# A change to a kernel

A Trainium2 kernel in raw Bass. Each change is traced through the code before it is run; then its result is given, and at the end why.

## The inputs

From the reference program:

~~~python
kernel_name = 'mk_adaln_ffn_d2_seqx_r4_22bd80'
~~~

The reference program's inputs, by name, type and shape:

~~~text
x: float32 [32, 64, 1024]
itok_B_0_15: int32 [32]
itok_B_3_7: int32 [32]
L0_cond_weights: float32 [16, 64, 64]
L0_ffn_lora_A: float32 [8, 16, 1024]
L0_ffn_lora_B: float32 [8, 1024, 16]
L0_ffn_W: float32 [1024, 1024]
L0_ffn_bias: float32 [1024]
L0_ffn_lora_weights: float32 [8]
L1_cond_A: float32 [8, 1024, 16]
L1_cond_B: float32 [8, 16, 1024]
L1_ffn_gate_codes: int32 [2752, 1024]
L1_ffn_gate_scales: float32 [2752, 16]
L1_ffn_up_codes: int32 [2752, 1024]
L1_ffn_up_scales: float32 [2752, 16]
L1_ffn_down_codes: int32 [1024, 2752]
L1_ffn_down_scales: float32 [1024, 43]
~~~

## The kernel

This version passes the check below. Parts that the changes do not touch are left out, as marked.

~~~python
from contextlib import ExitStack
import numpy as np
import concourse.bass as bass
from concourse import mybir
F32 = mybir.dt.float32
F32R = mybir.dt.float32r
I32 = mybir.dt.int32
ALU = mybir.AluOpType
ACT = mybir.ActivationFunctionType
ds = bass.ds
NF4 = [-1.0, -0.6961928009986877, -0.5250730514526367, -0.39491748809814453, -0.28444138169288635,
       -0.18477343022833234, -0.09105003625154495, 0.0, 0.07958029955625534, 0.16093020141124725,
       0.24611230194568634, 0.33791524171829224, 0.44070982933044434, 0.5626170039176941,
       0.7229568362236023, 1.0]
MID = 8
UPPER = [(0.08134990185499191, 0.07958029955625534), (0.0918029248714447, 0.06250645220279694),
         (0.12190713733434677, -0.046918708831071854), (0.2770431339740753, -0.9393019676208496)]
LOWER = [(0.09105003625154495, 0.09105003625154495), (0.09966794401407242, 0.11423040181398392),
         (0.1301555186510086, 0.2558600902557373), (0.30380719900131226, 1.430457592010498)]
LINES = [UPPER[0], UPPER[1], LOWER[0], LOWER[1], UPPER[2], LOWER[2], UPPER[3], LOWER[3]]
NLINES = len(LINES)
COMBOS = 7
def check_lines():
    for code, level in enumerate(NF4):
        at = [np.float32(np.float64(code - MID) * m + c) for m, c in UPPER + LOWER]
        up, low = max(0.0, *at[:4]), min(0.0, *at[4:])
        assert np.float32(up + low) == np.float32(level)
def adaln_ffn(nc, x, cond_id, adapter_id, cond_w, lora_a, lora_b, w0, bias0, lora_w, ad_a, ad_b,
              gate_codes, gate_scales, up_codes, up_scales, down_codes, down_scales, out):
    check_lines()
    SAMPLES, CH, D = x.shape
    P = 128
    ROWS = SAMPLES * CH
    NT = ROWS // P
    PER = P // CH
    DC = D // P
    HALF = 512
    NCOND = cond_w.shape[0]
    NAD, RANK, _ = ad_b.shape
    NR = NAD * RANK
    LORA_SCALE = 32 / lora_a.shape[1]
    HID = gate_codes.shape[0]
    BLK = D // gate_scales.shape[1]
    SB = gate_scales.shape[1]
    DSB = down_scales.shape[1]
    CHUNKS = HID // P
    REM = HID - CHUNKS * P
    G = 3
    GROUPS = CHUNKS // G
    NB = ROWS // HALF
    TPB = HALF // P
    ITER_A = 7
    UPI = 2 * CHUNKS // ITER_A
    TAIL_U = 2 * CHUNKS
    REST_U = TAIL_U + 1
    DOWN_U = REST_U + 1
    UNITS = DOWN_U + CHUNKS
    assert NR == P and 2 * REM == P and GROUPS * G == CHUNKS and ITER_A * UPI == TAIL_U
    assert UPI == 6 and NT == 2 * ITER_A + 2 and GROUPS % 2 == 1 and BLK == 64 and RANK == 16
    RING = 4
    x_rows = x.rearrange("s c d -> (s c) d")
    out_rows = out.rearrange("s c d -> (s c) d")
    x1_dram = nc.dram_tensor("x1_scratch", [ROWS, D], F32, kind="Internal").ap()
    ga_hi_dram = nc.dram_tensor("ga_hi_scratch", [CHUNKS + 1, P, 2 * P], F32, kind="Internal").ap()
    ga_lo_dram = nc.dram_tensor("ga_lo_scratch", [CHUNKS + 1, P, 2 * P], F32, kind="Internal").ap()
    with ExitStack() as ctx:
        def sb(name, shape, dt, where=ctx):
            return where.enter_context(nc.sbuf_tensor(name, shape, dt))
        def sem(name):
            return ctx.enter_context(nc.semaphore(name))
        ident = sb("ident", [P, P], F32)
        mid = sb("mid", [P, 1], I32)
        one = sb("one", [P, 1], F32)
# ... lines 74 to 123 left out
        ps_y = ctx.enter_context(nc.psum_tensor("ps_y", [P, D], F32))
        ps_z = ctx.enter_context(nc.psum_tensor("ps_z", [P, D], F32))
        ps_t = ctx.enter_context(nc.psum_tensor("ps_t", [P, D], F32))
        ps_g = ctx.enter_context(nc.psum_tensor("ps_g", [P, HALF], F32))
        ps_u = ctx.enter_context(nc.psum_tensor("ps_u", [P, HALF], F32))
# ... lines 129 to 145 left out
        consts_ready = sem("consts_ready")
# ... lines 147 to 171 left out
        y_lo_ready = sem("y_lo_ready")
        z_mm = sem("z_mm")
        xb_ready = sem("xb_ready")
        x1_ready = sem("x1_ready")
# ... lines 176 to 190 left out
        REST = -1
        def loads_of(pair, par, behind_tail=False):
            return 16 * (pair + 1 + (behind_tail and par == 0))
        def chunk_no(g, b, k):
            return b if is_rest(g) else NB * (1 + G * g) + G * b + k
        def is_rest(g):
            return isinstance(g, int) and g == REST
        def next_chunk(g, b, k, last):
            if k < 0 or k >= G or (b == NB - 1 and last):
                return None
            if b == NB - 1:
                return (0 if is_rest(g) else g + 1), 0, k
            return (g, b + 1, k) if k == 0 or not is_rest(g) else None
        def chunk_slot(g, b, k):
            return b % 2 if is_rest(g) else (G * b + k) % 2
        def next_units(g):
            return DOWN_U if is_rest(g) else DOWN_U + G * (g + 1)
        def wait(eng, semaphore, count):
            if not isinstance(count, int) or count > 0:
                eng.wait_ge(semaphore, count)
        block = ctx.enter_context(nc.Block())
        @block.sync
        def _(sp):
            def load_x(tile, slot):
                if not isinstance(tile, int) or tile > 1:
                    sp.wait_ge(y_mm, tile - 1)
                    sp.wait_ge(xb_ready, tile - 1)
                sp.dma_start(xs[:, slot, :], x_rows[ds(tile * P, P), :]).then_inc(x_in[slot], 16)
            def load_gu(n, par, chunk):
                wait(sp, lines, NLINES * (n - 1))
                sp.dma_start(codes[:, par, :], (up_codes if par else gate_codes)[ds(chunk * P, P), :]
                             ).then_inc(codes_in[par], 16)
            def load_down(n, par, col, width):
                sp.wait_ge(lines, NLINES * (n - 1))
                sp.dma_start(codes[:, par, :].rearrange("p (t i) -> p t i", t=DC)[:, :, 0:width],
                             down_codes.rearrange("(t p) i -> p t i", p=P)[:, :, ds(col, width)]
                             ).then_inc(codes_in[par], 16)
            def store_x1(tile):
                sp.wait_ge(x1_ready, tile + 1)
                sp.dma_start(x1_dram[ds(tile * P, P), :], x1s[:, :]).then_inc(x1_out, 16)
            def store_ga(chunk):
                sp.wait_ge(ga_split, chunk + 1)
                for src, dst in ((ga_hi, ga_hi_dram), (ga_lo, ga_lo_dram)):
                    sp.dma_start(dst[ds(chunk, 1), :, :].rearrange("a p n -> p a n"),
                                 src[:, :].bitcast(F32).rearrange("p (a n) -> p a n", a=1)
                                 ).then_inc(ga_out, 16)
            load_gu(0, 0, 0)
            sp.dma_start(cond_ids[:, :], cond_id.rearrange("(a s) -> a s", a=1)).then_inc(ids_in, 16)
            load_x(0, 0)
            load_x(1, 1)
            load_gu(1, 1, 0)
            sp.wait_ge(ids_in, 16)
            sp.wait_ge(bd_zeroed, 1)
            with sp.Fori(0, NT) as m:
                for half in range(PER):
                    cid = sp.value_load(cond_ids[0:1, ds(PER * m + half, 1)], min_val=0, max_val=NCOND - 1)
                    sp.dma_start(cond_bd[half * CH:(half + 1) * CH, ds(m, 1), half * CH:(half + 1) * CH],
                                 cond_w[ds(cid, 1), :, :].rearrange("a c e -> c a e")).then_inc(bd_in, 16)
            def iteration(i, last):
                for s in range(UPI):
                    n = UPI * i + s + 2
                    if not last or s < UPI - 2:
                        load_gu(n, s % 2, G * i + s // 2 + 1)
                    elif s == UPI - 2:
                        sp.wait_ge(lines, NLINES * (n - 1))
                        for half, src in enumerate((gate_codes, up_codes)):
                            sp.dma_start(codes[half * REM:(half + 1) * REM, 0, :], src[CHUNKS * P:HID, :]
                                         ).then_inc(codes_in[0], 16)
                    else:
                        load_down(n, 1, CHUNKS * P, REM)
                    if s == 1:
                        store_x1(2 * i)
                    if s == 2:
                        load_x(2 * i + 2, 0)
                        store_ga(G * i)
                    if s == 4:
                        store_ga(G * i + 1)
                        store_x1(2 * i + 1)
                    if s == 5:
                        load_x(2 * i + 3, 1)
                        store_ga(G * i + 2)
            with sp.Fori(0, ITER_A - 1) as i:
                iteration(i, False)
            iteration(ITER_A - 1, True)
            load_down(DOWN_U, 0, 0, P)
            store_x1(NT - 2)
            store_ga(CHUNKS)
            load_down(DOWN_U + 1, 1, P, P)
            store_x1(NT - 1)
            sp.wait_ge(z_mm, NT)
            sp.wait_ge(x1_out, 16 * NT)
            for b in range(NB):
                sp.dma_start(acc[:, b * TPB:(b + 1) * TPB, :],
                             x1_dram[b * HALF:(b + 1) * HALF, :].rearrange("(t p) d -> p t d", p=P)
                             ).then_inc(acc_in[b], 16)
            with sp.Fori(1, CHUNKS // 2) as j:
                for par in range(2):
                    load_down(DOWN_U + 2 * j + par, par, (2 * j + par) * P, P)
            load_down(DOWN_U + CHUNKS - 1, 0, (CHUNKS - 1) * P, P)
            for t in range(NT):
                sp.wait_ge(added, NT * GROUPS + t + 1)
                sp.dma_start(out_rows[t * P:(t + 1) * P, :], acc[:, t, :]).then_inc(out_done, 16)
            sp.wait_ge(out_done, 16 * NT)
        @block.gpsimd
        def _(pool):
            pool.memset(ident[:, :], 0.0).then_inc(ident_ready, 1)
            pool.wait_ge(ident_ready, 1)
            pool.affine_select(out=ident[:, :], in_=ident[:, :], compare_op=ALU.not_equal, fill=1.0, base=0,
                               pattern=[[-1, P]], channel_multiplier=1).then_inc(ident_ready, 1)
            pool.iota(part_i[:, :], pattern=[[0, 1]], base=0, channel_multiplier=1).then_inc(part_ready, 1)
            def shift(pair, par, behind_tail=False):
                pool.wait_ge(codes_in[par], loads_of(pair, par, behind_tail))
                pool.tensor_tensor(codes[:, par, :], codes[:, par, :], mid[:, :].to_broadcast([P, D]), ALU.subtract
                                   ).then_inc(shifted, 1)
            def scale(n, par, scales, part=None):
                pool.wait_ge(combo, COMBOS * (n + 1))
                v = val[:, par, :].rearrange("p (b j) -> p b j", j=BLK) if part is None else part
                pool.tensor_tensor(v, v, scales, ALU.mult).then_inc(scaled, 1)
            def gu_scale(chunk, kind):
                return gu_scales[:, ds(chunk, 1), kind, :].rearrange("p a b -> p (a b)").unsqueeze(2
                                 ).to_broadcast([P, SB, BLK])
            def add_bias(tile, slot, i):
                pool.wait_ge(x_in[slot], 16 * (i + 1))
                wait(pool, x1_out, 16 * tile)
                wait(pool, x1t_mm, tile)
                pool.tensor_tensor(x1s[:, :], xs[:, slot, :], bias_b[:, :], ALU.add).then_inc(xb_ready, 1)
            def split_ga(chunk):
                pool.wait_ge(ga_evac, chunk + 1)
                wait(pool, ga_out, 32 * chunk)
                pool.tensor_tensor(ga_hi[:, :], ga_f[:, :], one[:, :].to_broadcast([P, 2 * P]), ALU.mult
                                   ).then_inc(ga_step, 1)
                pool.wait_ge(ga_step, chunk + 1)
                pool.tensor_tensor(ga_lo[:, :], ga_f[:, :], ga_hi[:, :].bitcast(F32), ALU.subtract
                                   ).then_inc(ga_split, 1)
            def split_bx(tile):
                hi, lo = bx_hi[:, ds(tile * P, P)], bx_lo[:, ds(tile * P, P)]
                pool.wait_ge(bx_masked, tile + 1)
                pool.tensor_tensor(hi, bx_f[:, :], one[:, :].to_broadcast([P, P]), ALU.mult
                                   ).then_inc(bx_step, 1)
                pool.wait_ge(bx_step, tile + 1)
                pool.tensor_tensor(lo, bx_f[:, :], hi.bitcast(F32), ALU.subtract).then_inc(bx_split, 1)
            def iteration(i, last):
                for s in range(UPI):
                    n, par = UPI * i + s, s % 2
                    if s == 0:
                        add_bias(2 * i, 0, i)
                    if s == 3:
                        add_bias(2 * i + 1, 1, i)
                    shift(UPI // 2 * i + s // 2 + 1, par, last and s >= UPI - 2)
                    scale(n, par, gu_scale(G * i + s // 2, par))
                    if s == 2:
                        split_ga(G * i)
                        split_bx(2 * i)
                    if s == 4:
                        split_ga(G * i + 1)
                    if s == 5:
                        split_ga(G * i + 2)
                        split_bx(2 * i + 1)
            pool.memset(mid[:, :], MID).then_inc(consts_ready, 1)
            pool.memset(one[:, :], 1.0).then_inc(consts_ready, 1)
            pool.wait_ge(consts_ready, 2)
            shift(0, 0)
            shift(0, 1)
            pool.wait_ge(bias_in, 16)
            pool.wait_ge(scales_in, 16 * 5)
            pool.wait_ge(we_mm, DC)
            iteration(0, False)
            with pool.Fori(1, ITER_A - 1) as i:
                iteration(i, False)
            iteration(ITER_A - 1, True)
            def scale_down(c, n, par):
                v = val[:, par, :].rearrange("p (t b j) -> p t b j", t=DC, j=BLK)
                scale(n, par, d_scales[:, :, ds(2 * c, 2)].unsqueeze(3).to_broadcast([P, DC, 2, BLK]), v)
            add_bias(NT - 2, 0, ITER_A)
            scale(TAIL_U, 0, gu_scale(CHUNKS, 0))
            shift(DOWN_U // 2, 0, True)
            v = val[:, 1, :].rearrange("p (t j) -> p t j", t=DC)[:, :, 0:REM]
            scale(REST_U, 1, d_scales[:, :, DSB - 1:DSB].to_broadcast([P, DC, BLK]), v)
            split_ga(CHUNKS)
            split_bx(NT - 2)
            add_bias(NT - 1, 1, ITER_A)
            shift(DOWN_U // 2, 1, True)
            split_bx(NT - 1)
            with pool.Fori(0, (CHUNKS - 3) // 2) as j:
                for par in range(2):
                    c = 2 * j + par
                    shift(DOWN_U // 2 + j + 1, par, True)
                    scale_down(c, DOWN_U + c, par)
            for c in range(CHUNKS - 3, CHUNKS):
                if c + 2 < CHUNKS:
                    shift((DOWN_U + c) // 2 + 1, c % 2, True)
                scale_down(c, DOWN_U + c, c % 2)
        @block.scalar
        def _(act):
# ... lines 385 to 389 left out
            def load_w(jc):
                if jc >= 2:
                    act.wait_ge(we_mm, jc - 1)
                act.dma_start(w_chunk[jc % 2], w_qj[:, :, jc * P:(jc + 1) * P]).then_inc(w_in[jc % 2], 16)
# ... lines 394 to 400 left out
            for kind, src in enumerate((gate_scales, up_scales)):
                act.dma_start(gu_scales[:, 0:CHUNKS, kind, :],
                              src[0:CHUNKS * P, :].rearrange("(c p) b -> p c b", p=P)).then_inc(scales_in, 16)
                act.dma_start(gu_scales[kind * REM:(kind + 1) * REM, CHUNKS, 0, :], src[CHUNKS * P:HID, :]
                              ).then_inc(scales_in, 16)
            act.dma_start(d_scales[:, :, :], down_scales.rearrange("(t p) b -> p t b", p=P)
                          ).then_inc(scales_in, 16)
            def line(n, k, par):
                if k == 0:
                    act.wait_ge(shifted, n + 1)
                if k < RING:
                    wait(act, combo, COMBOS * n - 4 + k)
                elif k % 2 == 0:
                    act.wait_ge(combo, COMBOS * n + k // 2 - 1)
                slope, _ = LINES[k]
                act.activation(ring[:, k % RING, :], codes[:, par, :], ACT.Relu if k == 0 else ACT.Identity,
                               bias=line_c[:, k:k + 1], scale=slope).then_inc(lines, 1)
            def first_lines(n, par):
                for k in range(RING):
                    line(n, k, par)
            def last_lines(n, par):
                for k in range(RING, NLINES):
                    line(n, k, par)
            def evac_t(n, par):
                act.wait_ge(t_done, n + 1)
                wait(act, ga_mm, n - 1)
                act.activation(wt[:, par, :, :], ps_t[:, :].rearrange("p (q i) -> p q i", q=DC), ACT.Copy
                               ).then_inc(wt_ready, 1)
            def evac_y(tile):
                act.wait_ge(y_mm, tile + 1)
                wait(act, z_mm, tile)
                act.activation(y_hi[:, :, :].rearrange("p q t -> p (q t)"), ps_y[:, :], ACT.Copy
                               ).then_inc(y_hi_ready, 1)
            def evac_x1t(tile):
                act.wait_ge(x1t_mm, tile + 1)
                wait(act, bx_mm, tile)
                act.activation(x1t[:, :, :].rearrange("p q t -> p (q t)"), ps_y[:, :], ACT.Copy
                               ).then_inc(x1t_ready, 1)
            def evac_ga(chunk):
                act.wait_ge(ga_mm, 2 * chunk + 2)
                wait(act, ga_split, chunk)
                act.activation(ga_f[:, :], ps_g[:, 0:2 * P], ACT.Copy).then_inc(ga_evac, 1)
            act.wait_ge(setup_t, 1)
# ... lines 444 to 449 left out
            for jc in range(DC):
                if jc < RING:
                    line(0, jc, 0)
                if jc + 2 < DC:
                    load_w(jc + 2)
                act.wait_ge(we_mm, jc + 1)
                act.activation(we_hi[:, jc, :].rearrange("j (p q) -> j q p", q=DC),
                               ps_o[1 - jc % 2][:, :].rearrange("j (q p) -> j q p", q=DC), ACT.Copy
                               ).then_inc(we_hi_ready, 1)
            evac_y(0)
            last_lines(0, 0)
            def iteration(i):
                a, b = 2 * i, 2 * i + 1
                for s in range(UPI):
                    n, par = UPI * i + s, s % 2
                    if s == 2:
                        evac_x1t(a)
                        evac_ga(G * i)
                    if s == 5:
                        evac_x1t(b)
                    first_lines(n + 1, 1 - par)
                    if s == 2:
                        evac_y(b)
                    if s == 4:
                        evac_ga(G * i + 1)
                    evac_t(n, par)
                    if s == 5:
                        evac_y(a + 2)
                    last_lines(n + 1, 1 - par)
                evac_ga(G * i + 2)
            iteration(0)
            with act.Fori(1, ITER_A) as i:
                iteration(i)
            first_lines(REST_U, 1)
            evac_t(TAIL_U, 0)
            last_lines(REST_U, 1)
            evac_x1t(NT - 2)
            act.wait_ge(ga_mm, TAIL_U + 1)
            act.wait_ge(ga_split, CHUNKS)
            act.activation(ga_f[:, 0:P], ps_g[:, 0:P], ACT.Copy)
            act.activation(ga_f[:, P:P + REM], ps_g[:, REM:P], ACT.Copy)
            act.activation(ga_f[:, P + REM:2 * P], ps_g[:, 0:REM], ACT.Copy).then_inc(ga_evac, 1)
            evac_y(NT - 1)
            evac_x1t(NT - 1)
            def stage(g, k):
                chunk = CHUNKS if is_rest(g) else G * g + k
                for dst, src in ((st_hi, ga_hi_dram), (st_lo, ga_lo_dram)):
                    act.dma_start(dst[:, k:k + 1, :, :].bitcast(F32).rearrange("p a m i -> p a (m i)"),
                                  src[ds(chunk, 1), :, :].rearrange("a p n -> p a n")).then_inc(stage_in[k], 16)
            def silu(g, b, k):
                q, rows = chunk_no(g, b, k), REM if is_rest(g) else P
                act.wait_ge(gu_mm, q + 1)
                wait(act, inter_ready, q - 1)
                act.activation(silu_g[0:rows, chunk_slot(g, b, k), :], ps_g[0:rows, :], ACT.Silu
                               ).then_inc(silu_ready, 1)
            def inter_hi(g, b, k):
                q, rows = chunk_no(g, b, k), REM if is_rest(g) else P
                act.wait_ge(inter_ready, q + 1)
                act.activation(in_hi[0:rows, b % 2, k, :], inter[0:rows, chunk_slot(g, b, k), :], ACT.Copy
                               ).then_inc(in_hi_ready, 1)
            def evac_wd(n, gpar, k):
                act.wait_ge(t_done, n + 1)
                act.activation(wd_hi[:, gpar, k, :], ps_t[:, :], ACT.Copy).then_inc(wd_hi_ready, 1)
            def group(g, gpar, last=False):
                n0, npar = next_units(g), 1 - gpar
                for b in range(NB):
# ... lines 516 to 547 left out
        def _(dve):
# ... lines 549 to 570 left out
            for jc in range(DC):
                dve.wait_ge(we_hi_ready, jc + 1)
                dve.tensor_tensor(we_lo[:, jc, :].rearrange("j (p q) -> j q p", q=DC),
                                  ps_o[1 - jc % 2][:, :].rearrange("j (q p) -> j q p", q=DC),
                                  we_hi[:, jc, :].bitcast(F32).rearrange("j (p q) -> j q p", q=DC),
                                  ALU.subtract).then_inc(we_lo_ready, 1)
            def combine(n, par, ops):
                up, low = val[:, par, :], lower[:, :]
                for op in ops:
                    if op == 0:
                        dve.wait_ge(lines, NLINES * n + 2)
                        wait(dve, t_done, n - 1)
                        ins = dve.tensor_tensor(up, ring[:, 0, :], ring[:, 1, :], ALU.max)
                    elif op == 1:
                        dve.wait_ge(lines, NLINES * n + 4)
                        wait(dve, combo, COMBOS * n)
                        ins = dve.scalar_tensor_tensor(out=low, in0=ring[:, 2, :], scalar=0.0, in1=ring[:, 3, :],
                                                       op0=ALU.min, op1=ALU.min)
                    elif op < COMBOS - 1:
                        dve.wait_ge(lines, NLINES * n + op + 3)
                        dve.wait_ge(combo, COMBOS * n + op - 1)
                        ins = (dve.tensor_tensor(up, up, ring[:, op - 2, :], ALU.max) if op % 2 == 0 else
                               dve.tensor_tensor(low, low, ring[:, op - 2, :], ALU.min))
                    else:
                        dve.wait_ge(combo, COMBOS * n + COMBOS - 1)
                        ins = dve.tensor_tensor(up, up, low, ALU.add)
                    ins.then_inc(combo, 1)
            def low_y(tile):
                dve.wait_ge(y_hi_ready, tile + 1)
                dve.tensor_tensor(y_lo[:, :, :].rearrange("p q t -> p (q t)"), ps_y[:, :],
                                  y_hi[:, :, :].bitcast(F32).rearrange("p q t -> p (q t)"), ALU.subtract
                                  ).then_inc(y_lo_ready, 1)
            def sum_x1(tile):
                dve.wait_ge(z_mm, tile + 1)
                dve.wait_ge(xb_ready, tile + 1)
                dve.tensor_tensor(x1s[:, :], ps_z[:, :], x1s[:, :], ALU.add).then_inc(x1_ready, 1)
            def mask_bx(tile):
                dve.wait_ge(bx_mm, tile + 1)
                wait(dve, bx_split, tile)
                dve.tensor_tensor(bx_f[:, :].rearrange("p (s c) -> p s c", c=CH),
                                  ps_u[:, 0:P].rearrange("p (s c) -> p s c", c=CH),
                                  mask[:, ds(PER * tile, PER)].unsqueeze(2).to_broadcast([P, PER, CH]), ALU.mult
                                  ).then_inc(bx_masked, 1)
            def iteration(i):
                a, b = 2 * i, 2 * i + 1
                for s in range(UPI):
                    if s in (0, UPI // 2):
                        low_y(a if s == 0 else b)
                    combine(UPI * i + s, s % 2, range(COMBOS))
                    if s in (1, 4):
                        sum_x1(a if s == 1 else b)
                    if s in (2, 5):
                        mask_bx(a if s == 2 else b)
            dve.wait_ge(mask_step, 3)
            iteration(0)
            with dve.Fori(1, ITER_A) as i:
                iteration(i)
            low_y(NT - 2)
            combine(TAIL_U, 0, range(COMBOS))
            sum_x1(NT - 2)
            combine(REST_U, 1, range(COMBOS))
            mask_bx(NT - 2)
            low_y(NT - 1)
            sum_x1(NT - 1)
            mask_bx(NT - 1)
            def product(g, b, k):
                q, rows, slot = chunk_no(g, b, k), REM if is_rest(g) else P, chunk_slot(g, b, k)
                dve.wait_ge(silu_ready, q + 1)
                dve.tensor_tensor(inter[0:rows, slot, :], ps_u[0:rows, :], silu_g[0:rows, slot, :], ALU.mult
                                  ).then_inc(inter_ready, 1)
            def product_low(g, b, k):
                q, rows, slot = chunk_no(g, b, k), REM if is_rest(g) else P, chunk_slot(g, b, k)
                dve.wait_ge(in_hi_ready, q + 1)
                dve.tensor_tensor(in_lo[0:rows, b % 2, k, :], inter[0:rows, slot, :],
                                  in_hi[0:rows, b % 2, k, :].bitcast(F32), ALU.subtract).then_inc(in_lo_ready, 1)
            def low_wd(n, gpar, k):
                dve.wait_ge(wd_hi_ready, n - REST_U + 1)
                dve.tensor_tensor(wd_lo[:, gpar, k, :], ps_t[:, :], wd_hi[:, gpar, k, :].bitcast(F32), ALU.subtract
                                  ).then_inc(wd_lo_ready, 1)
            def accumulate(g, t):
                r = t if is_rest(g) else NT * (g + 1) + t
                if is_rest(g) and t % TPB == 0:
                    dve.wait_ge(acc_in[t // TPB], 16)
                dve.wait_ge(down_mm, r + 1)
                dve.tensor_tensor(acc[:, t, :], ps_o[t % 2][:, :], acc[:, t, :], ALU.add).then_inc(added, 1)
            def group(g, gpar, last=False):
                n0, npar = next_units(g), 1 - gpar
                for b in range(NB):
# ... lines 659 to 678 left out
        def _(pe):
            pe.wait_ge(ident_ready, 2)
            pe.wait_ge(lb_scaled, 1)
            for q in range(DC):
                ins = pe.transpose(ps_t[:, q * P:(q + 1) * P], lbq[:, q, :, :].rearrange("p n r -> p (n r)"), ident[:, :])
            ins.then_inc(setup_t, 1)
            pe.wait_ge(ad_b_in, 16)
            for q in range(DC):
                ins = pe.transpose(ps_y[:, q * P:(q + 1) * P], ad_braw[:, q * P:(q + 1) * P], ident[:, :])
            ins.then_inc(setup_t, 1)
            pe.wait_ge(setup_evac, 1)
            for jc in range(DC):
# ... lines 691 to 699 left out
                for q in range(DC):
                    ins = pe.matmul(ps[:, q * P:(q + 1) * P], w_chunk[jc % 2][:, q, :], ident[:, :],
                                    start=False, stop=q % 4 == 3)
                ins.then_inc(we_mm, 1)
            def cond_y(tile, slot, loads):
                pe.wait_ge(x_in[slot], 16 * loads)
                wait(pe, x1t_ready, tile)
                for jc in range(DC):
                    ins = pe.matmul(ps_y[:, jc * P:(jc + 1) * P], xs[:, slot, jc * P:(jc + 1) * P],
                                    cond_bd[:, ds(tile, 1), :].rearrange("p a n -> p (a n)"),
                                    start=True, stop=True)
                ins.then_inc(y_mm, 1)
            def ffn_z(tile):
                pe.wait_ge(y_lo_ready, tile + 1)
                wait(pe, x1_ready, tile)
                for jc in range(DC):
                    for p, (y, w) in enumerate(((y_hi, we_hi), (y_hi, we_lo), (y_lo, we_hi))):
                        for h in range(2):
                            ins = pe.matmul(ps_z[:, h * HALF:(h + 1) * HALF], y[:, jc, :],
                                            w[:, jc, h * HALF:(h + 1) * HALF],
                                            start=jc == 0 and p == 0, stop=jc == DC - 1 and p == 2)
                ins.then_inc(z_mm, 1)
            def turn_x1(tile):
                pe.wait_ge(x1_ready, tile + 1)
                for q in range(DC):
                    ins = pe.transpose(ps_y[:, q * P:(q + 1) * P], x1s[:, q * P:(q + 1) * P], ident[:, :])
                ins.then_inc(x1t_mm, 1)
            def adapter_bx(tile):
                pe.wait_ge(x1t_ready, tile + 1)
                wait(pe, bx_masked, tile)
                for q in range(DC):
                    ins = pe.matmul(ps_u[:, 0:P], ad_bt[:, q, :], x1t[:, q, :], start=q == 0, stop=q == DC - 1)
                ins.then_inc(bx_mm, 1)
            def turn_unit(n, par):
                pe.wait_ge(scaled, n + 1)
                wait(pe, wt_ready, n)
                v = val[:, par, :].rearrange("i (p q) -> i q p", q=DC)
                for q in range(DC):
                    ins = pe.transpose(ps_t[:, q * P:(q + 1) * P], v[:, q, :], ident[:, :])
                ins.then_inc(t_done, 1)
            def adapter_ga(n, par, chunk):
                pe.wait_ge(wt_ready, n + 1)
                if par == 0:
                    wait(pe, ga_evac, chunk)
                for q in range(DC):
                    ins = pe.matmul(ps_g[:, par * P:(par + 1) * P], ad_at[:, q, :, :].rearrange("p n r -> p (n r)"), wt[:, par, q, :],
                                    start=q == 0, stop=q == DC - 1)
                ins.then_inc(ga_mm, 1)
            def iteration(i):
                a, b, n, c = 2 * i, 2 * i + 1, UPI * i, G * i
                ffn_z(a)
                turn_unit(n, 0)
                adapter_ga(n, 0, c)
                turn_unit(n + 1, 1)
                turn_x1(a)
                adapter_ga(n + 1, 1, c)
                adapter_bx(a)
                cond_y(b, 1, i + 1)
                turn_unit(n + 2, 0)
                ffn_z(b)
                adapter_ga(n + 2, 0, c + 1)
                turn_unit(n + 3, 1)
                adapter_ga(n + 3, 1, c + 1)
                turn_unit(n + 4, 0)
                turn_x1(b)
                adapter_ga(n + 4, 0, c + 2)
                adapter_bx(b)
                cond_y(a + 2, 0, i + 2)
                turn_unit(n + 5, 1)
                adapter_ga(n + 5, 1, c + 2)
            pe.wait_ge(bd_in, 16 * SAMPLES)
            pe.wait_ge(we_lo_ready, DC)
            cond_y(0, 0, 1)
            pe.wait_ge(ad_at_ready, 1)
            iteration(0)
            with pe.Fori(1, ITER_A) as i:
                iteration(i)
            ffn_z(NT - 2)
            turn_unit(TAIL_U, 0)
            turn_x1(NT - 2)
            adapter_ga(TAIL_U, 0, CHUNKS)
            adapter_bx(NT - 2)
            cond_y(NT - 1, 1, NT // 2)
            ffn_z(NT - 1)
            turn_x1(NT - 1)
            adapter_bx(NT - 1)
            def turn_down(n, par):
                pe.wait_ge(scaled, n + 1)
                wait(pe, wd_lo_ready, n - REST_U)
                for t in range(DC):
                    ins = pe.transpose(ps_t[:, t * P:(t + 1) * P], val[:, par, t * P:(t + 1) * P], ident[:, :])
                ins.then_inc(t_done, 1)
            def gate_up(g, b, k):
                q = chunk_no(g, b, k)
                if b == 0:
                    loads = 1 if is_rest(g) else g + 1 + (k == 0)
                    pe.wait_ge(stage_in[k], 32 * loads)
                wait(pe, silu_ready, q)
                wait(pe, inter_ready, q)
                cols = slice(b * HALF, (b + 1) * HALF)
                for m, ps in enumerate((ps_g, ps_u)):
                    for p, (w, v) in enumerate(((st_hi, bx_hi), (st_hi, bx_lo), (st_lo, bx_hi))):
                        ins = pe.matmul(ps[:, :], w[:, k, m, :], v[:, cols], start=p == 0, stop=p == 2)
                ins.then_inc(gu_mm, 1)
            def down(g, b, s, gpar):
                chunks, rows = (1, REM) if is_rest(g) else (G, P)
# ... lines 806 to 808 left out
                if s == 0 and b == 0:
                    pe.wait_ge(wd_lo_ready, 1 if is_rest(g) else 1 + G * (g + 1))
                wait(pe, added, (t if is_rest(g) else NT * (g + 1) + t) - 1)
                for k in range(chunks):
                    for p, (v, w) in enumerate(((in_hi, wd_hi), (in_hi, wd_lo), (in_lo, wd_hi))):
                        for h in range(2):
                            ins = pe.matmul(ps_o[t % 2][:, h * HALF:(h + 1) * HALF],
                                            v[0:rows, b % 2, k, s * P:(s + 1) * P],
                                            w[0:rows, gpar, k, h * HALF:(h + 1) * HALF],
                                            start=k == 0 and p == 0, stop=k == chunks - 1 and p == 2)
                ins.then_inc(down_mm, 1)
            def group(g, gpar, last=False):
                n0, npar = next_units(g), 1 - gpar
                for b in range(NB):
                    for s in range(TPB):
                        down(g, b, s, gpar)
                        work = next_chunk(g, b, s, last)
                        if work:
                            gate_up(*work)
                        if s == 1 and b > 0 and not last:
                            turn_down(n0 + b - 1, (npar + b - 1) % 2)
# ... lines 830 to 839 left out
_INS = ["x", "itok_B_0_15", "itok_B_3_7", "L0_cond_weights", "L0_ffn_lora_A", "L0_ffn_lora_B", "L0_ffn_W",
        "L0_ffn_bias", "L0_ffn_lora_weights", "L1_cond_A", "L1_cond_B", "L1_ffn_gate_codes",
        "L1_ffn_gate_scales", "L1_ffn_up_codes", "L1_ffn_up_scales", "L1_ffn_down_codes", "L1_ffn_down_scales"]
def kernel(**inputs):
# ... lines 844 to 849 left out
    for name in _INS:
        a = _np.ascontiguousarray(inputs[name])
        arrays[f"in_{name}"] = a
        args.append(nc.dram_tensor(f"in_{name}", a.shape, _mybir.dt.from_np(a.dtype), kind="ExternalInput").ap())
    shape = inputs["x"].shape
    out = nc.dram_tensor("out", shape, _mybir.dt.float32, kind="ExternalOutput").ap()
# ... lines 856 to 859 left out
~~~

## The check

Each version is built for the chip and then run in the instruction-level simulator with its race detector on. The run must end, and the outputs must be finite and agree with the reference within bounds. A version can fail by a data race, a semaphore race, a deadlock, NaN or inf, wrong values, a read of memory that it has not written, or a refusal by the build. The simulator fills memory that was never written with NaN and refuses most reads of bytes that still belong to an earlier tile. The race detector takes semaphore waits and drains, with what follows from them, as order. Queue order serves between TensorE's matmuls and transposes, except in the row-tile case below; on another engine it does not order a compute instruction's write after an earlier compute instruction's read, whatever the distance. It also counts as data races, when nothing orders them, two engines on one PSUM bank and 32-partition quadrant, reads included; two matmuls from different row tiles of one tiling mode into one bank and quadrant; and two Pool instructions in which different Q7 cores both read or both write the same 16 partitions, the cores being counted from each operand's start partition. A wait on an engine's compute instruction covers its earlier compute instructions. Most reads of SBUF or PSUM bytes last written under another tensor's name are refused, padding included.

## Change 1, to the kernel above

~~~diff
--- before.py
+++ after.py
@@ -246,7 +246,7 @@
                     cid = sp.value_load(cond_ids[0:1, ds(PER * m + half, 1)], min_val=0, max_val=NCOND - 1)
                     sp.dma_start(cond_bd[half * CH:(half + 1) * CH, ds(m, 1), half * CH:(half + 1) * CH],
                                  cond_w[ds(cid, 1), :, :].rearrange("a c e -> c a e")).then_inc(bd_in, 16)
-            def iteration(i, last):
+            def iteration(i, first=False, last=False):
                 for s in range(UPI):
                     n = UPI * i + s + 2
                     if not last or s < UPI - 2:
@@ -258,24 +258,24 @@
                                          ).then_inc(codes_in[0], 16)
                     else:
                         load_down(n, 1, CHUNKS * P, REM)
-                    if s == 1:
-                        store_x1(2 * i)
-                    if s == 2:
-                        load_x(2 * i + 2, 0)
+                    if s == 1 and not first:
+                        store_ga(G * i - 1)
+                    if s % 3 == 2:
+                        load_x(2 * i + 2 + s // 3, s // 3)
+                        store_x1(2 * i + s // 3)
+                    if s == 3:
                         store_ga(G * i)
-                    if s == 4:
+                    if s == 5:
                         store_ga(G * i + 1)
-                        store_x1(2 * i + 1)
-                    if s == 5:
-                        load_x(2 * i + 3, 1)
-                        store_ga(G * i + 2)
-            with sp.Fori(0, ITER_A - 1) as i:
-                iteration(i, False)
-            iteration(ITER_A - 1, True)
+            iteration(0, first=True)
+            with sp.Fori(1, ITER_A - 1) as i:
+                iteration(i)
+            iteration(ITER_A - 1, last=True)
             load_down(DOWN_U, 0, 0, P)
+            load_down(DOWN_U + 1, 1, P, P)
+            store_ga(CHUNKS - 1)
             store_x1(NT - 2)
             store_ga(CHUNKS)
-            load_down(DOWN_U + 1, 1, P, P)
             store_x1(NT - 1)
             sp.wait_ge(z_mm, NT)
             sp.wait_ge(x1_out, 16 * NT)
@@ -329,47 +329,45 @@
                                    ).then_inc(bx_step, 1)
                 pool.wait_ge(bx_step, tile + 1)
                 pool.tensor_tensor(lo, bx_f[:, :], hi.bitcast(F32), ALU.subtract).then_inc(bx_split, 1)
-            def iteration(i, last):
+            def iteration(i, first=False, last=False):
                 for s in range(UPI):
                     n, par = UPI * i + s, s % 2
-                    if s == 0:
-                        add_bias(2 * i, 0, i)
+                    shift(UPI // 2 * i + s // 2 + 1, par, last and s >= UPI - 2)
+                    if s % 3 == 0:
+                        add_bias(2 * i + s // 3, s // 3, i)
+                    if s == 1 and not first:
+                        split_bx(2 * i - 1)
+                        split_ga(G * i - 1)
                     if s == 3:
-                        add_bias(2 * i + 1, 1, i)
-                    shift(UPI // 2 * i + s // 2 + 1, par, last and s >= UPI - 2)
+                        split_ga(G * i)
+                    if s == 4:
+                        split_bx(2 * i)
+                    if s == 5:
+                        split_ga(G * i + 1)
                     scale(n, par, gu_scale(G * i + s // 2, par))
-                    if s == 2:
-                        split_ga(G * i)
-                        split_bx(2 * i)
-                    if s == 4:
-                        split_ga(G * i + 1)
-                    if s == 5:
-                        split_ga(G * i + 2)
-                        split_bx(2 * i + 1)
-            pool.memset(mid[:, :], MID).then_inc(consts_ready, 1)
-            pool.memset(one[:, :], 1.0).then_inc(consts_ready, 1)
-            pool.wait_ge(consts_ready, 2)
             shift(0, 0)
             shift(0, 1)
             pool.wait_ge(bias_in, 16)
             pool.wait_ge(scales_in, 16 * 5)
             pool.wait_ge(we_mm, DC)
-            iteration(0, False)
+            iteration(0, first=True)
             with pool.Fori(1, ITER_A - 1) as i:
-                iteration(i, False)
-            iteration(ITER_A - 1, True)
+                iteration(i)
+            iteration(ITER_A - 1, last=True)
             def scale_down(c, n, par):
                 v = val[:, par, :].rearrange("p (t b j) -> p t b j", t=DC, j=BLK)
                 scale(n, par, d_scales[:, :, ds(2 * c, 2)].unsqueeze(3).to_broadcast([P, DC, 2, BLK]), v)
+            shift(DOWN_U // 2, 0, True)
             add_bias(NT - 2, 0, ITER_A)
             scale(TAIL_U, 0, gu_scale(CHUNKS, 0))
-            shift(DOWN_U // 2, 0, True)
+            shift(DOWN_U // 2, 1, True)
+            split_bx(NT - 3)
+            split_ga(CHUNKS - 1)
             v = val[:, 1, :].rearrange("p (t j) -> p t j", t=DC)[:, :, 0:REM]
             scale(REST_U, 1, d_scales[:, :, DSB - 1:DSB].to_broadcast([P, DC, BLK]), v)
             split_ga(CHUNKS)
+            add_bias(NT - 1, 1, ITER_A)
             split_bx(NT - 2)
-            add_bias(NT - 1, 1, ITER_A)
-            shift(DOWN_U // 2, 1, True)
             split_bx(NT - 1)
             with pool.Fori(0, (CHUNKS - 3) // 2) as j:
                 for par in range(2):
@@ -456,33 +454,34 @@
                 act.activation(we_hi[:, jc, :].rearrange("j (p q) -> j q p", q=DC),
                                ps_o[1 - jc % 2][:, :].rearrange("j (q p) -> j q p", q=DC), ACT.Copy
                                ).then_inc(we_hi_ready, 1)
-            evac_y(0)
             last_lines(0, 0)
-            def iteration(i):
-                a, b = 2 * i, 2 * i + 1
+            def iteration(i, first=False):
                 for s in range(UPI):
-                    n, par = UPI * i + s, s % 2
-                    if s == 2:
-                        evac_x1t(a)
-                        evac_ga(G * i)
-                    if s == 5:
-                        evac_x1t(b)
-                    first_lines(n + 1, 1 - par)
-                    if s == 2:
-                        evac_y(b)
-                    if s == 4:
-                        evac_ga(G * i + 1)
-                    evac_t(n, par)
-                    if s == 5:
-                        evac_y(a + 2)
+                    n, par, tile = UPI * i + s, s % 2, 2 * i + s // 3
+                    if s % 3 == 0:
+                        evac_y(tile)
+                    line(n + 1, 0, 1 - par)
+                    line(n + 1, 1, 1 - par)
+                    if s % 3 == 2:
+                        evac_x1t(tile)
+                    line(n + 1, 2, 1 - par)
+                    line(n + 1, 3, 1 - par)
+                    if s == 1 and not first:
+                        evac_ga(G * i - 1)
+                    if s in (3, 5):
+                        evac_ga(G * i + s // 2 - 1)
+                    if s > 0 or not first:
+                        evac_t(n - 1, 1 - par)
                     last_lines(n + 1, 1 - par)
-                evac_ga(G * i + 2)
-            iteration(0)
+            iteration(0, first=True)
             with act.Fori(1, ITER_A) as i:
                 iteration(i)
+            evac_y(NT - 2)
             first_lines(REST_U, 1)
+            evac_t(TAIL_U - 1, 1)
+            last_lines(REST_U, 1)
+            evac_ga(CHUNKS - 1)
             evac_t(TAIL_U, 0)
-            last_lines(REST_U, 1)
             evac_x1t(NT - 2)
             act.wait_ge(ga_mm, TAIL_U + 1)
             act.wait_ge(ga_split, CHUNKS)
@@ -611,26 +610,31 @@
                                   ps_u[:, 0:P].rearrange("p (s c) -> p s c", c=CH),
                                   mask[:, ds(PER * tile, PER)].unsqueeze(2).to_broadcast([P, PER, CH]), ALU.mult
                                   ).then_inc(bx_masked, 1)
-            def iteration(i):
-                a, b = 2 * i, 2 * i + 1
+            def iteration(i, first=False):
                 for s in range(UPI):
-                    if s in (0, UPI // 2):
-                        low_y(a if s == 0 else b)
-                    combine(UPI * i + s, s % 2, range(COMBOS))
-                    if s in (1, 4):
-                        sum_x1(a if s == 1 else b)
-                    if s in (2, 5):
-                        mask_bx(a if s == 2 else b)
+                    n, par, tile = UPI * i + s, s % 2, 2 * i + s // 3
+                    combine(n, par, (0, 1))
+                    if s % 3 == 0:
+                        low_y(tile)
+                    combine(n, par, (2, 3, 4))
+                    if s == 3 or (s == 0 and not first):
+                        mask_bx(tile - 1)
+                    combine(n, par, (5, 6))
+                    if s % 3 == 1:
+                        sum_x1(tile)
             dve.wait_ge(mask_step, 3)
-            iteration(0)
+            iteration(0, first=True)
             with dve.Fori(1, ITER_A) as i:
                 iteration(i)
+            combine(TAIL_U, 0, (0, 1))
             low_y(NT - 2)
-            combine(TAIL_U, 0, range(COMBOS))
+            combine(TAIL_U, 0, (2, 3, 4))
+            mask_bx(NT - 3)
+            combine(TAIL_U, 0, (5, 6))
+            combine(REST_U, 1, range(COMBOS))
             sum_x1(NT - 2)
-            combine(REST_U, 1, range(COMBOS))
+            low_y(NT - 1)
             mask_bx(NT - 2)
-            low_y(NT - 1)
             sum_x1(NT - 1)
             mask_bx(NT - 1)
             def product(g, b, k):
@@ -709,16 +713,18 @@
                                     cond_bd[:, ds(tile, 1), :].rearrange("p a n -> p (a n)"),
                                     start=True, stop=True)
                 ins.then_inc(y_mm, 1)
-            def ffn_z(tile):
-                pe.wait_ge(y_lo_ready, tile + 1)
-                wait(pe, x1_ready, tile)
-                for jc in range(DC):
+            def ffn_z(tile, part):
+                if part == 0:
+                    pe.wait_ge(y_lo_ready, tile + 1)
+                    wait(pe, x1_ready, tile)
+                for jc in range(part * DC // 2, (part + 1) * DC // 2):
                     for p, (y, w) in enumerate(((y_hi, we_hi), (y_hi, we_lo), (y_lo, we_hi))):
                         for h in range(2):
                             ins = pe.matmul(ps_z[:, h * HALF:(h + 1) * HALF], y[:, jc, :],
                                             w[:, jc, h * HALF:(h + 1) * HALF],
                                             start=jc == 0 and p == 0, stop=jc == DC - 1 and p == 2)
-                ins.then_inc(z_mm, 1)
+                if part == 1:
+                    ins.then_inc(z_mm, 1)
             def turn_x1(tile):
                 pe.wait_ge(x1_ready, tile + 1)
                 for q in range(DC):
@@ -745,42 +751,42 @@
                     ins = pe.matmul(ps_g[:, par * P:(par + 1) * P], ad_at[:, q, :, :].rearrange("p n r -> p (n r)"), wt[:, par, q, :],
                                     start=q == 0, stop=q == DC - 1)
                 ins.then_inc(ga_mm, 1)
-            def iteration(i):
-                a, b, n, c = 2 * i, 2 * i + 1, UPI * i, G * i
-                ffn_z(a)
-                turn_unit(n, 0)
-                adapter_ga(n, 0, c)
-                turn_unit(n + 1, 1)
-                turn_x1(a)
-                adapter_ga(n + 1, 1, c)
-                adapter_bx(a)
-                cond_y(b, 1, i + 1)
-                turn_unit(n + 2, 0)
-                ffn_z(b)
-                adapter_ga(n + 2, 0, c + 1)
-                turn_unit(n + 3, 1)
-                adapter_ga(n + 3, 1, c + 1)
-                turn_unit(n + 4, 0)
-                turn_x1(b)
-                adapter_ga(n + 4, 0, c + 2)
-                adapter_bx(b)
-                cond_y(a + 2, 0, i + 2)
-                turn_unit(n + 5, 1)
-                adapter_ga(n + 5, 1, c + 2)
+            def iteration(i, first=False):
+                for half in range(2):
+                    tile = 2 * i + half
+                    for s in range(3):
+                        n, par = UPI * i + 3 * half + s - 1, (half + s + 1) % 2
+                        chunk = G * i + (3 * half + s - 1) // 2
+                        unit = not (first and half == 0 and s == 0)
+                        if s == 2:
+                            turn_x1(tile)
+                        if unit:
+                            turn_unit(n, par)
+                        if s < 2:
+                            ffn_z(tile, s)
+                        else:
+                            cond_y(tile + 1, 1 - half, i + 1 + half)
+                        if unit:
+                            adapter_ga(n, par, chunk)
+                    adapter_bx(tile)
             pe.wait_ge(bd_in, 16 * SAMPLES)
             pe.wait_ge(we_lo_ready, DC)
             cond_y(0, 0, 1)
             pe.wait_ge(ad_at_ready, 1)
-            iteration(0)
+            iteration(0, first=True)
             with pe.Fori(1, ITER_A) as i:
                 iteration(i)
-            ffn_z(NT - 2)
+            turn_unit(TAIL_U - 1, 1)
+            ffn_z(NT - 2, 0)
+            adapter_ga(TAIL_U - 1, 1, CHUNKS - 1)
             turn_unit(TAIL_U, 0)
+            ffn_z(NT - 2, 1)
+            adapter_ga(TAIL_U, 0, CHUNKS)
             turn_x1(NT - 2)
-            adapter_ga(TAIL_U, 0, CHUNKS)
+            cond_y(NT - 1, 1, NT // 2)
             adapter_bx(NT - 2)
-            cond_y(NT - 1, 1, NT // 2)
-            ffn_z(NT - 1)
+            ffn_z(NT - 1, 0)
+            ffn_z(NT - 1, 1)
             turn_x1(NT - 1)
             adapter_bx(NT - 1)
             def turn_down(n, par):
~~~

### Trace

1. Hunks in diff order.
 - SP `iteration`: moves `store_x1`, `store_ga` and `load_x` later; touches `x1s`, `ga_hi`/`ga_lo`, `x1_out`, `ga_out`. Iteration 0 is peeled, and both `load_down` come before the last stores.
 - Pool `iteration`: `shift` goes first, and `split_*` move later, some into the next trip. The two `memset`s of `mid` and `one`, and `pool.wait_ge(consts_ready, 2)`, are deleted. The tail is reordered.
 - ACT: `evac_y` starts each half, `evac_t` lags one unit, `evac_x1t` and `evac_ga` move; banks of `ps_y`, `ps_t`, `ps_g`.
 - DVE: `combine` is split around `low_y` and `mask_bx`; `mask_bx` moves into the next half.
 - PE `ffn_z` is split in two parts in `ps_z`; only part 1 increments `z_mm`.
 - PE `iteration`: units lag by one; the tail is reordered.

2. SP, first trip. At s=2, `load_x(2, 0)` needs `y_mm` 1 and `xb_ready` 1; `store_x1(0)` needs `x1_ready` 1. Does Pool's `add_bias(1)` (s=3) still find `x1_out` 16? The store is issued at SP s=2 behind `load_gu(4)`, which needs `lines` 24. ACT's s=1 finishes unit 2, which is 24 lines. That closes. `store_ga(0)` at s=3 needs `ga_split` 1, which Pool gives at s=3.

3. Pool, removed block. The deleted lines are `pool.memset(mid[:, :], MID).then_inc(consts_ready, 1)`, `pool.memset(one[:, :], 1.0).then_inc(consts_ready, 1)` and the wait for 2. Question: who now writes `mid` and `one` before their first reads? No added line writes either tensor. The readers remain: `shift` subtracts `mid[:, :].to_broadcast([P, D])`, while `split_ga` and `split_bx` multiply by `one[:, :].to_broadcast(...)`. In the earlier code exactly two increments met the wait for 2, one per memset, both on Pool, so these were the constants' initialisation. `ident` keeps its own memset; it is another tensor.

4. Could an omitted line write them? Omitted lines are unchanged by the diff. A second write of `mid` there would have overlapped the Pool memset, and no wait in Pool's `shift` other than `consts_ready` stands for such a writer before `shift(0, 0)`, whose only remaining wait is `codes_in[0]` ≥ 16, a DMA completion for the codes. So nothing in the Pool stream orders any foreign write of `mid` before this read. The two names are allocated early in the outer `ctx`, as `mid = sb("mid", [P, 1], I32)` and `one = sb("one", [P, 1], F32)`; allocating does not write.

5. Following it: Pool clears `ident_ready` and `part_ready` work, then `shift(0, 0)` reads all 128 partitions of `mid`, 4 bytes each, never written. That is an int32 operand, so its fill pattern is not arithmetically a NaN; the shifted codes would be garbage integers rather than `code - 8`. Later `split_ga(0)` reads `one`, never written either, with an fp32 NaN fill. The unwritten read of `mid` precedes that of `one`, on every schedule.

6. Does anything certain stop the run before that? Before `shift(0, 0)` the changed streams contribute nothing: SP's `load_gu(0, 0, 0)` has no effective wait, so `codes_in[0]` reaches 16. The read is reached.

7. ACT and DVE, first trip, for deadlock. ACT s=0: `evac_y(0)` on `y_mm` 1, lines of unit 1. `line(1, 3)` needs `combo` 6, met by DVE `combine(0, ...)`; `low_y(0)` inside it needs `y_hi_ready` 1, issued earlier by `evac_y(0)`. s=1: `evac_t(0)` needs `t_done` 1, from `turn_unit(0, 0)` on `scaled` 1, which needs `combo` 7. DVE s=1 ends with `sum_x1(0)` on `z_mm` 1: PE issues `ffn_z(0, 1)` before `adapter_ga(0)`, so it does not depend on `evac_t(0)`. That holds.

8. s=2 and 3: `evac_x1t(0)` needs `x1t_mm` 1; PE `turn_x1(0)` follows `adapter_ga(0)`, fed by `evac_t(0)` in ACT s=1. `line(4, 3)` needs `combo` 27, so op 5 of unit 3, behind `mask_bx(0)`; this needs `bx_mm` 1, behind `adapter_ga(1)` and hence `evac_t(1)` in ACT s=2. No cycle. `adapter_ga(2, 0, 1)` needs `ga_evac` 1, and ACT s=3 issues `evac_ga(0)` before `evac_t(2)`.

9. Middle trip, i=3: PE half 0, s=0 gives n=17, par=1, chunk 9+(-1)//2=8. ACT s=0 issues `evac_t(17, 1)`, s=1 `evac_ga(8)` on `ga_mm` 18. Pool s=1 `split_bx(5)` needs `bx_masked` 6, from DVE s=0 `mask_bx(5)`. Indices agree.

10. PSUM: is `ps_z` overwritten early? `ffn_z(tile, 0)` waits `x1_ready` ≥ tile, after the DVE read. `start` is true only at jc 0, p 0, so the second half accumulates; the transposes between are in `ps_t`. `cond_y` writes `ps_y` only after `x1t_ready`. `evac_y` overwrites `y_hi` after `z_mm`.

11. Tail. TAIL_U is 42 and REST_U is 43. `load_down(DOWN_U + 1, ...)` needs 352 lines, supplied once ACT finishes REST_U; `combine(REST_U)` needs `t_done` 42 from `turn_unit(41)`. `add_bias(15)` needs `x1_out` 240, and SP stores tile 14 without needing tile 15. `split_ga(CHUNKS)` needs `ga_out` 32·CHUNKS, met by `store_ga(CHUNKS - 1)`. No cycle found. `down` and `group` are partly omitted and are not changed.

12. Weighing. The reordering itself appears ordered, but the deletion leaves `mid` and `one` without a writer. The first Pool `shift` reads unwritten `mid` on every schedule; the read of `one` comes only downstream. The forecast is a read of memory never written, with NaN as the second candidate if only the spread of the fill is reported.

Verdict before the run: it reads memory that it has not written, or goes out of bounds (chance of passing: 4 in 100).

### Result

The version read memory that it had not written, or went out of bounds.

~~~text
RuntimeError: Attempt to read data for sbuf tensor mid (id: 7) accessed memory that's uninitialized
~~~

## Trying a fix

Steps 3 to 5 found this: the message's `mid` (id 7) is the tensor that `shift(0, 0)` reads after its memset was deleted. The repair restores both memsets, since `one` has the same fault, and the wait for `consts_ready` 2, before the first `shift`.

~~~diff
--- before.py
+++ after.py
@@ -346,4 +346,7 @@
                         split_ga(G * i + 1)
                     scale(n, par, gu_scale(G * i + s // 2, par))
+            pool.memset(mid[:, :], MID).then_inc(consts_ready, 1)
+            pool.memset(one[:, :], 1.0).then_inc(consts_ready, 1)
+            pool.wait_ge(consts_ready, 2)
             shift(0, 0)
             shift(0, 1)
~~~

Both constants are again written before their only printed readers, and the wait for 2 orders those writes ahead of them. No tensor or semaphore is added. The early stop hid the whole reordered schedule, so a race or deadlock could still show, most likely in the tail. There, the waits on `lines` 352, `t_done` 42, `ga_out` and `x1_out` close without a cycle, which makes a pass likely. Chance of passing: 94 in 100.

The patched version passed the check.

The run confirms that the version passes the simulator's check with both constants written; the patched version was not run on a chip. The patch cures the fault for `mid`, and for `one`, which no message named. It undoes only the deletion, three lines, and keeps the reordering. The wait for 2 adds no order beyond the kernel's own. No run tested a reordered hunk alone, so none is proven apart from the others.

## Why change 1 failed

The deciding rule is the check's: a version can fail by a read of memory that it has not written, as the Pool `tensor_tensor` in `shift` does here by reading `mid`. Before the change, two Pool memsets supplied 8 and 1.0, and the wait for both increments ordered them ahead of the first `shift`. The message gives the tensor, not the instruction; `shift(0, 0)` is the likely reader, being first in the printed Pool order.

A chip would go wrong as well (not run): by the code, no printed instruction of the failing version sets either constant, so the code shift and the `hi` splits would use whatever SBUF held.

The trace in hindsight. Steps 3 and 5 decided it.

One false wording, in step 4: "no wait in Pool's `shift` other than `consts_ready`". `shift` contains only the `codes_in` wait; the `consts_ready` wait stood ahead of it in the Pool stream. Step 1 is also false on `load_x`: it stays at s=2 and s=5 with the same tiles and slots, and only the `store_x1` and `store_ga` calls move later around it.

Step 4's exclusion of a writer in the left-out lines was inference; the message shows for `mid` only that nothing had written it when it was read. Step 5's read of `one` was not observed. Step 11 leaned on the partly omitted `down` and `group` being unchanged.

The recounted values 24, 27, 352 and 240 hold. The patched version keeps the reordering and passes, which supports steps 7 to 11 in the simulator only.

To carry over. When a scheduling change also deletes initialising memsets and their wait, search for each tensor's remaining writer before its first read; allocating it with `sb` writes nothing.
